# A change to a kernel

A Trainium2 kernel in Tile for eight cores. Each change is traced through the code before it is run; then its result is given, and at the end why.

## The inputs

From the reference program:

~~~python
kernel_name = 'mk_prb_d1_jaxref_r4_da2450'
~~~

The reference program's inputs, by name, type and shape, before any split over the cores:

~~~text
L0_attn_x: bfloat16 [32, 512, 256]
L0_attn_Wq: bfloat16 [256, 256]
L0_attn_bq: bfloat16 [256]
L0_attn_Wk: bfloat16 [256, 256]
L0_attn_bk: bfloat16 [256]
L0_attn_Wv: bfloat16 [256, 256]
L0_attn_bv: bfloat16 [256]
L0_attn_Wp: bfloat16 [256, 256]
L0_attn_bp: bfloat16 [256]
L0_attn_Wo: bfloat16 [256, 256]
L0_attn_bo: bfloat16 [256]
L0_attn_u: bfloat16 [1, 16, 1, 16]
L0_attn_v: bfloat16 [1, 16, 1, 16]
L0_ffn_gate_w: bfloat16 [256, 8]
L0_ffn_w1: bfloat16 [8, 256, 1024]
L0_ffn_w2: bfloat16 [8, 1024, 256]
~~~

## The kernel

This version passes the check below. Lines that stand in the diff are not repeated here, as marked.

~~~python
import numpy as np
import ml_dtypes
import concourse.bass as bass
from concourse import mybir
BF = mybir.dt.bfloat16
F32 = mybir.dt.float32
U16 = mybir.dt.uint16
ACTF = mybir.ActivationFunctionType
ALU = mybir.AluOpType
AX = mybir.AxisListType
NF = 44
KHI = 33
NR = 2 * NF - 1
NP = 88
EPS = 1e-5
def input_shard_spec():
    return {"L0_attn_x": (("core_a", "core_b", "hbm"), None, None)}
def _tables():
    idx = np.arange(128.0)
    w = 10000.0 ** (-2 * idx / 256)
    fr = np.concatenate([np.linspace(0, w[KHI], NF - KHI), w[:KHI]])
    mm = np.arange(512.0)
    E = np.concatenate([np.sin(mm[:, None] * w), np.cos(mm[:, None] * w)], 1)
    m = mm - 255.5
    B = np.concatenate([np.cos(m[:, None] * fr), np.sin(m[:, None] * fr[1:])], 1)
    M = np.linalg.lstsq(B, E, rcond=1e-13)[0]
    def tab(a):
        a = a[:, None] * fr
        return np.concatenate([np.cos(a), np.sin(a[:, 1:])], 1).T
    j = np.arange(512.0)
    EL = np.zeros((96, 512))
    EU = np.zeros((96, 512))
    EL[:NR] = tab(j - 0.5)
    EU[:NR] = tab(j - 512.5)
    EL[NP] = 1.0
    EU[NP + 1] = 1.0
    b = (j[None, :] - 256.0) * fr[:, None]
    CS = np.zeros((96, 2, 512))
    CS[:NF, 0] = np.cos(b)
    CS[NF:NR, 0] = np.cos(b[1:])
    CS[:NF, 1] = -np.sin(b)
    CS[NF:NR, 1] = np.sin(b[1:])
    MX = np.zeros((256, 194))
    MX[:, :NR] = M.T
    MX[:, 96 + 1:96 + NF] = M[NF:].T
    MX[:, 96 + NF:96 + NR] = M[1:NF].T
    em1 = np.concatenate([np.cos(-256.5 * fr), np.sin(-256.5 * fr[1:])])
    MX[:, 192] = M.T @ em1
    BPI = np.zeros((1, 194))
    BPI[0, 0] = 1.0
    BPI[0, 192] = 1.0
    return EL, EU, CS, MX, BPI
def _bf(a):
    return np.ascontiguousarray(a).astype(ml_dtypes.bfloat16)
def kernel(tc, ins, outs):
    nc = tc.nc
    PS = bass.MemoryType.PSUM
    DR = bass.MemoryType.DRAM
    out = outs[0]
    xin_d = ins["L0_attn_x"]
    EL, EU, CS, MX, BPI = _tables()
    p = np.arange(128)
    ident = np.eye(128)
    iota = np.tile(np.arange(128.0)[None], (128, 1))
    mxh = _bf(MX).astype(np.float64)
    mxl = MX - mxh
    mxp = np.zeros((128, 2, 2, 194))
    for d in range(2):
        mxp[:, d, 0] = mxh[128 * d:128 * d + 128]
        mxp[:, d, 1] = mxl[128 * d:128 * d + 128]
    hm = np.zeros((128, 2, 16))
    for hf in range(2):
        for r in range(128):
            hm[r, hf, hf * 8 + r // 16] = 1.0
    bpi = np.zeros((128, 194))
    bpi[0] = BPI[0]
    c16_np = np.concatenate(
        [ident, iota, mxp.reshape(128, -1), hm.reshape(128, -1), bpi], 1)
    O_ID, O_IO, O_MX = 0, 128, 256
# ... lines 80 to 90 stand in the diff
    mk_d = nc.inline_tensor(mask_np, name="umask")
    vec, act, pool, pe, sp = nc.vector, nc.scalar, nc.gpsimd, nc.tensor, nc.sync
    with (
        tc.tile_pool(name="keep", bufs=1) as keep,
        tc.tile_pool(name="dram", bufs=1, space=DR) as dram,
    ):
        x_sb = keep.tile([128, 16, 256], BF, name="x_sb")
        for b in range(4):
            sp.dma_start(out=x_sb[:, 4 * b:4 * b + 4, :],
# ... lines 100 to 106 stand in the diff
        id32 = c32[:, 0:128]
        def wload(name, n):
            t = keep.tile([128, 2, n], BF, name=name.lower() + "_w")
            act.dma_start(out=t[:], in_=ins["L0_" + name].rearrange("(c p) n -> p c n", p=128))
            return t
        gw = wload("ffn_gate_w", 8)
        wq = wload("attn_Wq", 256)
        wk = wload("attn_Wk", 256)
        wv = wload("attn_Wv", 256)
        wp = wload("attn_Wp", 256)
        wo = wload("attn_Wo", 256)
        cols_b = keep.tile([128, 5, 2], BF, name="cols_b")
        for i, nm in enumerate(["attn_bq", "attn_bk", "attn_bv"]):
            act.dma_start(out=cols_b[:, i, :], in_=ins["L0_" + nm].rearrange("(c p) -> p c", p=128))
        for i, nm in enumerate(["attn_u", "attn_v"]):
            act.dma_start(out=cols_b[:, 3 + i, :],
                          in_=ins["L0_" + nm].rearrange("a h b q -> (a h b q)").rearrange("(c p) -> p c", p=128))
# ... lines 124 to 159 stand in the diff
            tc.tile_pool(name="pps", bufs=3, space=PS) as pps,
            tc.tile_pool(name="pps1", bufs=1, space=PS) as pps1,
        ):
            cols = pro.tile([128, 5, 2], F32, name="cols")
            vec.tensor_copy(cols[:], cols_b[:])
            bqu = pro.tile([128, 2], F32, name="bqu")
            bqv = pro.tile([128, 2], F32, name="bqv")
# ... lines 167 to 199 stand in the diff
                    pe.matmul(zp[:, t, :], xT[:, d, t * 128:(t + 1) * 128], gw[:, d, :],
                              start=(d == 0), stop=(d == 1))
            gs = pps1.tile([128, 8], F32, name="gs", tag="m2")
            for d in range(2):
                pe.matmul(gs[:], ones[:], gw[:, d, :], start=(d == 0), stop=(d == 1))
            gss = pro.tile([128, 8], F32, name="gss")
            vec.tensor_copy(gss[:], gs[:])
            z = pro.tile([128, 16, 8], F32, name="z")
            B168 = [128, 16, 8]
            vec.tensor_tensor(z[:], mean[:].unsqueeze(2).broadcast_to(B168),
                              gss[:].unsqueeze(1).broadcast_to(B168), op=ALU.mult)
            vec.tensor_tensor(z[:], zp[:], z[:], op=ALU.subtract)
            vec.tensor_tensor(z[:], z[:], rstd[:].unsqueeze(2).broadcast_to(B168), op=ALU.mult)
            zm = pro.tile([128, 16], F32, name="zm")
            vec.tensor_reduce(zm[:], z[:], axis=AX.X, op=ALU.max)
            vec.tensor_tensor(z[:], z[:], zm[:].unsqueeze(2).broadcast_to(B168), op=ALU.subtract)
            act.activation(z[:], z[:], ACTF.Exp)
            zs = pro.tile([128, 16], F32, name="zs")
            vec.tensor_reduce(zs[:], z[:], axis=AX.X, op=ALU.add)
            zr = pro.tile([128, 16], F32, name="zr")
            vec.reciprocal(zr[:], zs[:])
            for b in range(4):
# ... lines 222 to 283 stand in the diff
            vec.tensor_copy(pr[:], ptp[:])
            wk_a = pro.tile([32, 512], F32, name="wk_a")
            vec.tensor_copy(wk_a[:], pr[:])
            m8 = None
            for r in range(16):
                m8 = prt.tile([32, 8], F32, name="m8")
                vec.max(m8[:], wk_a[:])
                if r < 15:
                    vec.match_replace(wk_a[:], m8[:], wk_a[:], -1.0)
            thr = pro.tile([32, 1], F32, name="thr")
            vec.tensor_copy(thr[:], m8[:, 7:8])
            gt = pro.tile([32, 512], F32, name="gt")
            cnt = pro.tile([32, 1], F32, name="cnt")
            vec.tensor_scalar(gt[:], pr[:], thr[:], 0.0, op0=ALU.is_gt, op1=ALU.add, accum_out=cnt[:])
            need = pro.tile([32, 1], F32, name="need")
            vec.tensor_scalar(need[:], cnt[:], -1.0, 128.0, op0=ALU.mult, op1=ALU.add)
            eq = pro.tile([32, 512], F32, name="eq")
            vec.tensor_scalar(eq[:], pr[:], thr[:], None, op0=ALU.is_equal)
            one_r = pro.tile([32, 512], F32, name="one_r")
            vec.memset(one_r[:], 1.0)
            ce = pro.tile([32, 512], F32, name="ce")
            vec.tensor_tensor_scan(ce[:], one_r[:], eq[:], 0.0, op0=ALU.mult, op1=ALU.add)
            vec.scalar_tensor_tensor(ce[:], ce[:], need[:], eq[:], op0=ALU.is_le, op1=ALU.mult)
            vec.tensor_tensor(gt[:], gt[:], ce[:], op=ALU.add)
            vec.tensor_tensor_scan(ce[:], one_r[:], gt[:], 0.0, op0=ALU.mult, op1=ALU.add)
            vec.tensor_tensor(ce[:], ce[:], gt[:], op=ALU.mult)
            pos = pro.tile([32, 512], F32, name="pos")
            vec.tensor_scalar(pos[:], ce[:], -1.0, None, op0=ALU.add)
            posb = pro.tile([32, 512], BF, name="posb")
# ... lines 313 to 393 stand in the diff
                    ga = psG.tile([96, 512], F32, name="ga", tag="ga")
# ... lines 395 to 502 stand in the diff
~~~

## The check

Each version is built for the chip and then run in the instruction-level simulator with its race detector on. The run must end, and the outputs must be finite and agree with the reference within bounds. A version can fail by a data race, a semaphore race, a deadlock, NaN or inf, wrong values, a read of memory that it has not written, or a refusal by the build. The simulator fills memory that was never written with NaN and refuses most reads of bytes that still belong to an earlier tile. Tile gives a tile its slot at its first write; tiles of one tag take their slots in the order in which the code first writes them, while other ready work may be reordered; a deadlock over slots is found when the kernel is built.

## Change 1, to the kernel above

~~~diff
--- before.py
+++ after.py
@@ -80,11 +80,10 @@
     O_HM = O_MX + 4 * 194
     O_BP = O_HM + 32
     c32_np = np.concatenate(
-        [ident, ((p // 16) % 2 == 0)[:, None], ((p // 16) % 2 == 1)[:, None], p[:, None]], 1
+        [ident, ((p // 16) % 2 == 0)[:, None], ((p // 16) % 2 == 1)[:, None], p[:, None], (p != 127)[:, None]], 1
     ).astype(np.float32)
     etab_np = np.concatenate([EL[:, None], EU[:, None], CS], 1)
-    mask_np = (p[:, None] > p[None, :127]).astype(np.uint16)
-    mask_np = np.ascontiguousarray(np.repeat(mask_np[:, None], 2, 1))
+    mask_np = np.ascontiguousarray((p[:, None] > p[None, :126] + 1).astype(np.uint16))
     c16_d = nc.inline_tensor(_bf(c16_np), name="c16")
     c32_d = nc.inline_tensor(np.ascontiguousarray(c32_np), name="c32")
     et_d = nc.inline_tensor(_bf(etab_np), name="etab")
@@ -100,7 +99,7 @@
                          in_=xin_d[b].rearrange("(t p) d -> p t d", p=128))
         c16 = keep.tile([128, c16_np.shape[1]], BF, name="c16t")
         act.dma_start(out=c16[:], in_=c16_d[:])
-        c32 = keep.tile([128, 131], F32, name="c32t")
+        c32 = keep.tile([128, 132], F32, name="c32t")
         act.dma_start(out=c32[:], in_=c32_d[:])
         idb = c16[:, O_ID:O_ID + 128]
         iot = c16[:, O_IO:O_IO + 128]
@@ -124,36 +123,42 @@
         brow = keep.tile([1, 2, 256], BF, name="brow")
         act.dma_start(out=brow[:, 0, :], in_=ins["L0_attn_bp"].rearrange("(a n) -> a n", a=1))
         act.dma_start(out=brow[:, 1, :], in_=ins["L0_attn_bo"].rearrange("(a n) -> a n", a=1))
-        umask = keep.tile([128, 2, 127], U16, name="umask_t")
+        umask = keep.tile([128, 126], U16, name="umask_t")
         act.dma_start(out=umask[:], in_=mk_d[:])
         cst = keep.tile([96, 2, 512], BF, name="cst")
         act.dma_start(out=cst[:], in_=et_d[:, 2:4, :])
+        NG = 8
         KL = [keep.tile([128, 4, 512], BF, name=f"KL{i}") for i in range(2)]
         KU = [keep.tile([128, 4, 512], BF, name=f"KU{i}") for i in range(2)]
-        GX = [keep.tile([128, 4, 514], BF, name=f"GX{i}") for i in range(2)]
+        GX = [keep.tile([128, 4, 514], BF, name=f"GX{i}") for i in range(NG)]
+        PT = [keep.tile([128, 8 + 2048], BF, name=f"PT{i}") for i in range(3)]
         for i in range(2):
             pool.memset(KL[i][96:128], 0.0)
             pool.memset(KU[i][96:128], 0.0)
-            pool.memset(GX[i][:], 0.0)
-            for h in range(4):
-                act.dma_start(out=KL[i][0:96, h, :], in_=et_d[:, 0, :])
-                act.dma_start(out=KU[i][0:96, h, :], in_=et_d[:, 1, :])
+        for i in range(NG):
+            pool.memset(GX[i][64:96], 0.0)
+            pool.memset(GX[i][96:128, :, 0:1], 0.0)
+        for i in range(3):
+            pool.memset(PT[i][:, 0:8], 0.0)
         xn = keep.tile([128, 16, 256], BF, name="xn")
         qvT = keep.tile([128, 2, 2048], BF, name="qvT")
         V = keep.tile([128, 16, 16, 17], BF, name="V")
+        EV = keep.tile([128, 16, 16, 17], BF, name="EV")
         h2 = keep.tile([128, 4, 8, 256], BF, name="h2")
         pT = keep.tile([128, 4, 4, 8], F32, name="pT")
         pTb = keep.tile([128, 4, 4, 8], BF, name="pTb")
         posT = keep.tile([128, 4, 32], F32, name="posT")
-        nS = keep.tile([128, 16, 16], F32, name="nS")
+        sdc = keep.tile([128, 16, 16], F32, name="sdc")
         ATz = keep.tile([128, 2, 2, 192], BF, name="ATz")
         bo_r = keep.tile([1, 256], BF, name="bo_r")
         ones = keep.tile([128, 128], BF, name="ones")
         vec.memset(ones[:], 1.0)
-        vec.memset(V[:, :, :, 16:17], 1.0)
+        pool.memset(V[:, :, :, 16:17], 1.0)
         qu_d = dram.tile([256, 2048], BF, name="qu_d")
         k_d = dram.tile([256, 2048], BF, name="k_d")
         pos_d = dram.tile([32, 512], BF, name="pos_d")
+        y_d = [dram.tile([128, 1024], BF, name=f"y_d{b}") for b in range(3)]
+        r_d = [dram.tile([8, 128 * 1024], BF, name=f"r_d{b}") for b in range(3)]
         with (
             tc.tile_pool(name="pro", bufs=1) as pro,
             tc.tile_pool(name="prt", bufs=3) as prt,
@@ -167,33 +172,36 @@
             vec.tensor_tensor(bqu[:], cols[:, 0, :], cols[:, 3, :], op=ALU.add)
             vec.tensor_tensor(bqv[:], cols[:, 0, :], cols[:, 4, :], op=ALU.add)
             mv = pro.tile([128, 16, 2], F32, name="mv")
-            for t in range(16):
-                st = prt.tile([128, 6], F32, name="st")
-                vec.bn_stats(st[:], x_sb[:, t, :])
-                vec.bn_aggr(mv[:, t, :], st[:])
-            sd = pro.tile([128, 16], F32, name="sd")
-            vec.tensor_scalar(sd[:], mv[:, :, 1], EPS, None, op0=ALU.add)
-            act.activation(sd[:], sd[:], ACTF.Sqrt)
+            mean = pro.tile([128, 16], F32, name="mean")
             rstd = pro.tile([128, 16], F32, name="rstd")
-            vec.reciprocal(rstd[:], sd[:])
-            mean = pro.tile([128, 16], F32, name="mean")
-            vec.tensor_copy(mean[:], mv[:, :, 0])
-            for t in range(16):
-                vec.tensor_scalar(xn[:, t, :], x_sb[:, t, :], mean[:, t:t + 1], rstd[:, t:t + 1],
-                                  op0=ALU.subtract, op1=ALU.mult)
             xT = pro.tile([128, 2, 2048], BF, name="xT")
             xnT = pro.tile([128, 2, 2048], BF, name="xnT")
-            for src, dst, eng in ((x_sb, xT, 0), (xn, xnT, 1)):
-                for b in range(4):
-                    for d in range(2):
-                        tp = pps.tile([128, 512], BF, name="tp", tag="tp")
-                        for t in range(4):
-                            pe.transpose(tp[:, t * 128:(t + 1) * 128],
-                                         src[:, 4 * b + t, d * 128:(d + 1) * 128], idb)
-                        if (b + d) % 2:
-                            vec.tensor_copy(dst[:, d, b * 512:(b + 1) * 512], tp[:])
-                        else:
-                            act.copy(dst[:, d, b * 512:(b + 1) * 512], tp[:])
+            def flip(src, dst, b, eng):
+                for d in range(2):
+                    tp = pps.tile([128, 512], BF, name="tp", tag="tp", bufs=2)
+                    for t in range(4):
+                        pe.transpose(tp[:, t * 128:(t + 1) * 128],
+                                     src[:, 4 * b + t, d * 128:(d + 1) * 128], idb)
+                    if eng == 0:
+                        vec.tensor_copy(dst[:, d, b * 512:(b + 1) * 512], tp[:])
+                    else:
+                        act.copy(dst[:, d, b * 512:(b + 1) * 512], tp[:])
+            for b in range(4):
+                bs = slice(4 * b, 4 * b + 4)
+                for t in range(4 * b, 4 * b + 4):
+                    st = prt.tile([128, 6], F32, name="st")
+                    vec.bn_stats(st[:], x_sb[:, t, :])
+                    vec.bn_aggr(mv[:, t, :], st[:])
+                sd = prt.tile([128, 4], F32, name="sd")
+                vec.tensor_scalar(sd[:], mv[:, bs, 1], EPS, None, op0=ALU.add)
+                act.activation(sd[:], sd[:], ACTF.Sqrt)
+                vec.reciprocal(rstd[:, bs], sd[:])
+                vec.tensor_copy(mean[:, bs], mv[:, bs, 0])
+                for t in range(4 * b, 4 * b + 4):
+                    vec.tensor_scalar(xn[:, t, :], x_sb[:, t, :], mean[:, t:t + 1], rstd[:, t:t + 1],
+                                      op0=ALU.subtract, op1=ALU.mult)
+                flip(x_sb, xT, b, 1)
+                flip(xn, xnT, b, 0)
             zp = pps1.tile([128, 16, 8], F32, name="zp", tag="m1")
             for t in range(16):
                 for d in range(2):
@@ -222,62 +230,7 @@
                 vec.tensor_tensor(pT[:, :, b, :], z[:, 4 * b:4 * b + 4, :],
                                   zr[:, 4 * b:4 * b + 4].unsqueeze(2).broadcast_to([128, 4, 8]), op=ALU.mult)
             vec.tensor_copy(pTb[:], pT[:])
-            for hf in range(2):
-                for c in range(4):
-                    pq = pps.tile([128, 512], F32, name="pq", tag="pq")
-                    for d in range(2):
-                        pe.matmul(pq[:], wq[:, d, hf * 128:(hf + 1) * 128], xnT[:, d, c * 512:(c + 1) * 512],
-                                  start=(d == 0), stop=(d == 1))
-                    qu = prt.tile([128, 512], BF, name="qu")
-                    act.activation(qu[:], pq[:], ACTF.Identity, bias=bqu[:, hf:hf + 1])
-                    vec.tensor_scalar(qvT[:, hf, c * 512:(c + 1) * 512], pq[:], bqv[:, hf:hf + 1], None, op0=ALU.add)
-                    sp.dma_start(out=qu_d[hf * 128:(hf + 1) * 128, c * 512:(c + 1) * 512], in_=qu[:])
-                    pk = pps.tile([128, 512], F32, name="pk", tag="pq")
-                    for d in range(2):
-                        pe.matmul(pk[:], wk[:, d, hf * 128:(hf + 1) * 128], xnT[:, d, c * 512:(c + 1) * 512],
-                                  start=(d == 0), stop=(d == 1))
-                    kk = prt.tile([128, 512], BF, name="kk")
-                    act.activation(kk[:], pk[:], ACTF.Identity, bias=cols[:, 1, hf:hf + 1])
-                    sp.dma_start(out=k_d[hf * 128:(hf + 1) * 128, c * 512:(c + 1) * 512], in_=kk[:])
-            for t in range(0, 16, 2):
-                pv = pps.tile([128, 2, 256], F32, name="pv", tag="pq")
-                for k in range(2):
-                    for d in range(2):
-                        pe.matmul(pv[:, k, :], xnT[:, d, (t + k) * 128:(t + k + 1) * 128], wv[:, d, :],
-                                  start=(d == 0), stop=(d == 1))
-                vec.tensor_copy(V[:, t:t + 2, :, 0:16], pv[:].rearrange("p k (h q) -> p k h q", q=16))
-            at_f = pro.tile([128, 2, 193], F32, name="at_f")
-            for hf in range(2):
-                pa = pps1.tile([128, 194], F32, name="pa", tag="m2")
-                n = 0
-                for d in range(2):
-                    for lo in range(2):
-                        o = O_MX + (d * 2 + lo) * 194
-                        pe.matmul(pa[:], wp[:, d, hf * 128:(hf + 1) * 128], c16[:, o:o + 194],
-                                  start=(n == 0), stop=False)
-                        n += 1
-                pe.matmul(pa[:], brow[0:1, 0, hf * 128:(hf + 1) * 128], c16[0:1, O_BP:O_BP + 194],
-                          start=False, stop=True)
-                vec.tensor_copy(at_f[:, hf, :], pa[:, 0:193])
-                for par in range(2):
-                    vec.tensor_scalar(ATz[:, hf, par, :], at_f[:, hf, 0:192], c32[:, 128 + par:129 + par], None,
-                                      op0=ALU.mult)
-            bd = pro.tile([128, 2, 16], BF, name="bd")
-            for hf in range(2):
-                vec.tensor_scalar(bd[:, hf, :], c16[:, O_HM + 16 * hf:O_HM + 16 * hf + 16],
-                                  at_f[:, hf, 192:193], None, op0=ALU.mult)
-            psn = pps1.tile([128, 16, 16], F32, name="psn", tag="m1")
-            for t in range(16):
-                for hf in range(2):
-                    pe.matmul(psn[:, t, :], qvT[:, hf, t * 128:(t + 1) * 128], bd[:, hf, :],
-                              start=(hf == 0), stop=(hf == 1))
-            vec.tensor_scalar(nS[:], psn[:], -1.0, None, op0=ALU.mult)
-            pb = pps1.tile([1, 256], F32, name="pb", tag="m2")
-            for d in range(2):
-                pe.matmul(pb[:], cols_b[:, 2, d:d + 1], wo[:, d, :], start=(d == 0), stop=False)
-            pe.matmul(pb[:], ones[0:1, 0:1], brow[0:1, 1, :], start=False, stop=True)
-            vec.tensor_copy(bo_r[:], pb[:])
-            ptp = pps1.tile([32, 512], F32, name="ptp", tag="m1")
+            ptp = pps1.tile([32, 512], F32, name="ptp", tag="m3")
             for t in range(4):
                 pe.transpose(ptp[:, t * 128:(t + 1) * 128], pT[:, t].rearrange("p b e -> p (b e)"), id32)
             pr = pro.tile([32, 512], F32, name="pr")
@@ -313,81 +266,92 @@
             vec.tensor_copy(posb[:], pos[:])
             sp.dma_start(out=pos_d[:], in_=posb[:])
             for t in range(4):
-                ptt = pps1.tile([128, 32], F32, name="ptt", tag="m2")
+                ptt = pps1.tile([128, 32], F32, name="ptt", tag="m3")
                 pe.transpose(ptt[:], pos[:, t * 128:(t + 1) * 128], id32[0:32, 0:32])
                 vec.tensor_copy(posT[:, t, :], ptt[:])
+            quT = pro.tile([128, 2, 2048], BF, name="quT")
+            kT = pro.tile([128, 2, 2048], BF, name="kT")
+            for c in range(4):
+                cs = slice(c * 512, (c + 1) * 512)
+                for hf in range(2):
+                    hs = slice(hf * 128, (hf + 1) * 128)
+                    pq = pps.tile([128, 512], F32, name="pq", tag="pq")
+                    for d in range(2):
+                        pe.matmul(pq[:], wq[:, d, hs], xnT[:, d, cs], start=(d == 0), stop=(d == 1))
+                    act.activation(quT[:, hf, cs], pq[:], ACTF.Identity, bias=bqu[:, hf:hf + 1])
+                    act.activation(qvT[:, hf, cs], pq[:], ACTF.Identity, bias=bqv[:, hf:hf + 1])
+                    pk = pps.tile([128, 512], F32, name="pk", tag="pq")
+                    for d in range(2):
+                        pe.matmul(pk[:], wk[:, d, hs], xnT[:, d, cs], start=(d == 0), stop=(d == 1))
+                    act.activation(kT[:, hf, cs], pk[:], ACTF.Identity, bias=cols[:, 1, hf:hf + 1])
+                    sp.dma_start(out=qu_d[hs, cs], in_=quT[:, hf, cs])
+                    sp.dma_start(out=k_d[hs, cs], in_=kT[:, hf, cs])
+            for t in range(0, 16, 2):
+                pv = pps.tile([128, 2, 256], F32, name="pv", tag="pq")
+                for k in range(2):
+                    for d in range(2):
+                        pe.matmul(pv[:, k, :], xnT[:, d, (t + k) * 128:(t + k + 1) * 128], wv[:, d, :],
+                                  start=(d == 0), stop=(d == 1))
+                act.copy(V[:, t:t + 2, :, 0:16], pv[:].rearrange("p k (h q) -> p k h q", q=16))
+            sp.dma_start(out=EV[0:127], in_=V[1:128])
+            sp.dma_start(out=EV[127:128, 0:15], in_=V[0:1, 1:16])
+            sp.dma_start(out=EV[127:128, 15:16], in_=V[0:1, 15:16])
+            prd = pro.tile([128, 2, 2048], BF, name="prd")
+            pool.memset(prd[:, :, 2047:2048], 0.0)
+            for hf in range(2):
+                pool.tensor_tensor(prd[:, hf, 0:2047], quT[:, hf, 0:2047], kT[:, hf, 1:2048], op=ALU.mult)
+            psn = pps1.tile([128, 16, 16], F32, name="psn", tag="m1")
+            for t in range(16):
+                for hf in range(2):
+                    pe.matmul(psn[:, t, :], prd[:, hf, t * 128:(t + 1) * 128],
+                              c16[:, O_HM + 16 * hf:O_HM + 16 * hf + 16],
+                              start=(hf == 0), stop=(hf == 1))
+            vec.tensor_copy(sdc[:], psn[:])
+            at_f = pro.tile([128, 2, 193], F32, name="at_f")
+            for hf in range(2):
+                pa = pps1.tile([128, 194], F32, name="pa", tag="m2")
+                n = 0
+                for d in range(2):
+                    for lo in range(2):
+                        o = O_MX + (d * 2 + lo) * 194
+                        pe.matmul(pa[:], wp[:, d, hf * 128:(hf + 1) * 128], c16[:, o:o + 194],
+                                  start=(n == 0), stop=False)
+                        n += 1
+                pe.matmul(pa[:], brow[0:1, 0, hf * 128:(hf + 1) * 128], c16[0:1, O_BP:O_BP + 194],
+                          start=False, stop=True)
+                vec.tensor_copy(at_f[:, hf, :], pa[:, 0:193])
+                for par in range(2):
+                    vec.tensor_scalar(ATz[:, hf, par, :], at_f[:, hf, 0:192], c32[:, 128 + par:129 + par], None,
+                                      op0=ALU.mult)
+            pb = pps1.tile([1, 256], F32, name="pb", tag="m2")
+            for d in range(2):
+                pe.matmul(pb[:], cols_b[:, 2, d:d + 1], wo[:, d, :], start=(d == 0), stop=False)
+            pe.matmul(pb[:], ones[0:1, 0:1], brow[0:1, 1, :], start=False, stop=True)
+            vec.tensor_copy(bo_r[:], pb[:])
         with (
-            tc.tile_pool(name="fw", bufs=2) as fw,
-            tc.tile_pool(name="fs", bufs=2) as fs,
-            tc.tile_pool(name="fps", bufs=2, space=PS) as fps,
-            tc.tile_pool(name="fph", bufs=3, space=PS) as fph,
-            tc.tile_pool(name="fpo", bufs=2, space=PS) as fpo,
-            tc.tile_pool(name="fpg", bufs=1, space=PS) as fpg,
+            tc.tile_pool(name="at", bufs=2) as at,
+            tc.tile_pool(name="psG", bufs=1, space=PS) as psG,
         ):
-            for e in range(8):
-                w1 = fw.tile([128, 2, 1024], BF, name="w1")
-                sp.dma_start(out=w1[:], in_=ins["L0_ffn_w1"][e].rearrange("(c p) n -> p c n", p=128))
-                w2 = fw.tile([128, 8, 256], BF, name="w2")
-                sp.dma_start(out=w2[:], in_=ins["L0_ffn_w2"][e].rearrange("(c p) n -> p c n", p=128))
-                sel = fs.tile([128, 4, 4, 128], BF, name="sel")
-                for b in range(4):
-                    for t in range(4):
-                        vec.tensor_scalar(sel[:, b, t, :], iot, posT[:, t, 8 * b + e:8 * b + e + 1], None,
-                                          op0=ALU.is_equal)
-                xi = fs.tile([128, 2, 512], BF, name="xi")
-                for d in range(2):
-                    px = fps.tile([128, 512], F32, name="px")
-                    for b in range(4):
-                        for t in range(4):
-                            pe.matmul(px[:, b * 128:(b + 1) * 128], xn[:, 4 * b + t, d * 128:(d + 1) * 128],
-                                      sel[:, b, t, :], start=(t == 0), stop=(t == 3))
-                    vec.tensor_copy(xi[:, d, :], px[:])
-                pg = fpg.tile([128, 4], F32, name="pg")
-                for b in range(4):
-                    for t in range(4):
-                        pe.matmul(pg[:, b:b + 1], sel[:, b, t, :], pTb[:, t, b, e:e + 1],
-                                  start=(t == 0), stop=(t == 3))
-                g = fs.tile([128, 4], F32, name="g")
-                vec.tensor_copy(g[:], pg[:])
-                hid = fs.tile([128, 8, 512], BF, name="hid")
-                for f in range(8):
-                    ph = fph.tile([128, 512], F32, name="ph")
-                    for d in range(2):
-                        pe.matmul(ph[:], w1[:, d, f * 128:(f + 1) * 128], xi[:, d, :],
-                                  start=(d == 0), stop=(d == 1))
-                    act.activation(hid[:, f, :], ph[:], ACTF.Gelu_apprx_tanh)
-                for b in range(4):
-                    po = fpo.tile([128, 256], F32, name="po")
-                    for f in range(8):
-                        pe.matmul(po[:], hid[:, f, b * 128:(b + 1) * 128], w2[:, f, :],
-                                  start=(f == 0), stop=(f == 7))
-                    vec.tensor_scalar(h2[:, b, e, :], po[:], g[:, b:b + 1], None, op0=ALU.mult)
-        with (
-            tc.tile_pool(name="rc", bufs=1) as rc,
-            tc.tile_pool(name="at", bufs=2) as at,
-            tc.tile_pool(name="at3", bufs=4) as at3,
-            tc.tile_pool(name="psS", bufs=2, space=PS) as psS,
-            tc.tile_pool(name="psU", bufs=1, space=PS) as psU,
-            tc.tile_pool(name="psG", bufs=2, space=PS) as psG,
-            tc.tile_pool(name="psA", bufs=1, space=PS) as psA,
-        ):
-            every = [rc.tile([128, 8, 4, 256], BF, name=f"ev{b}") for b in range(4)]
             steps = [(b, hg, hh) for b in range(4) for hg in range(4) for hh in range(4)]
+            N = len(steps)
             state = {}
-            def load_group(b, hg):
-                i = (b * 4 + hg) % 2
-                cs = slice(b * 512, (b + 1) * 512)
-                rs = slice(hg * 64, hg * 64 + 64)
-                ksrc = k_d[rs, cs].rearrange("(h q) t -> q h t", q=16)
-                qsrc = qu_d[rs, cs].rearrange("(h q) t -> q h t", q=16)
-                sp.dma_start(out=KL[i][96:112, :, :], in_=ksrc)
-                sp.dma_start(out=KU[i][112:128, :, :], in_=ksrc)
-                sp.dma_start(out=GX[i][96:112, :, 0:512], in_=qsrc)
-                sp.dma_start(out=GX[i][112:128, :, 1:513], in_=qsrc)
+            def load_q(g):
+                b, hg = divmod(g, 4)
+                gx = GX[g % NG]
+                qsrc = qu_d[hg * 64:hg * 64 + 64, b * 512:(b + 1) * 512].rearrange("(h q) t -> q h t", q=16)
+                sp.dma_start(out=gx[96:112, :, 0:512], in_=qsrc)
+                sp.dma_start(out=gx[112:128, :, 1:513], in_=qsrc)
+            def load_k(g):
+                b, hg = divmod(g, 4)
+                ksrc = k_d[hg * 64:hg * 64 + 64, b * 512:(b + 1) * 512].rearrange("(h q) t -> q h t", q=16)
+                sp.dma_start(out=KL[g % 2][96:112, :, :], in_=ksrc)
+                sp.dma_start(out=KU[g % 2][112:128, :, :], in_=ksrc)
             def stage_g(n):
                 b, hg, hh = steps[n]
                 h = hg * 4 + hh
-                i = (b * 4 + hg) % 2
+                gx = GX[(n // 4) % NG]
+                if hh == 0:
+                    load_q(n // 4)
                 hf, r0, par = h // 8, 32 * ((h % 8) // 2), h % 2
                 tt = at.tile([NP, 2, 512], BF, name="tt")
                 for wch in range(2):
@@ -395,108 +359,181 @@
                     pe.matmul(ga[:], ATz[r0:r0 + 32, hf, par, wch * 96:wch * 96 + 96],
                               qvT[r0:r0 + 32, hf, b * 512:(b + 1) * 512], start=True, stop=True)
                     vec.tensor_tensor(tt[:, wch, :], ga[0:NP, :], cst[0:NP, wch, :], op=ALU.mult)
-                pool.tensor_tensor(GX[i][0:NP, hh, 0:512], tt[:, 0, :], tt[:, 1, :], op=ALU.add)
-                dl = at.tile([128, 4, 128], BF, name="dl")
-                for t in range(4):
-                    vec.tensor_scalar(dl[:, t, :], idb, nS[:, 4 * b + t, h:h + 1], None, op0=ALU.mult)
-                state[n] = dict(dl=dl)
-            def stage_s(n):
-                b, hg, hh = steps[n]
-                i = (b * 4 + hg) % 2
-                kl, ku, gx = KL[i], KU[i], GX[i]
-                dl = state[n]["dl"]
-                pts = []
-                for tp in range(2):
-                    S = psS.tile([128, 2, 512], F32, name="S")
-                    U = psU.tile([128, 2, 128], F32, name="U")
-                    for k in range(2):
-                        t = 2 * tp + k
+                pool.tensor_tensor(gx[0:NP, hh, 0:512], tt[:, 0, :], tt[:, 1, :], op=ALU.add)
+            ng_done = 0
+            with (
+                tc.tile_pool(name="fw", bufs=2) as fw,
+                tc.tile_pool(name="fs", bufs=2) as fs,
+                tc.tile_pool(name="fps", bufs=1, space=PS) as fps,
+                tc.tile_pool(name="fph", bufs=3, space=PS) as fph,
+                tc.tile_pool(name="fpo", bufs=2, space=PS) as fpo,
+                tc.tile_pool(name="fpg", bufs=1, space=PS) as fpg,
+            ):
+                for i in range(2):
+                    for h in range(4):
+                        act.dma_start(out=KL[i][0:96, h, :], in_=et_d[:, 0, :])
+                        act.dma_start(out=KU[i][0:96, h, :], in_=et_d[:, 1, :])
+                for e in range(8):
+                    w1 = fw.tile([128, 2, 1024], BF, name="w1")
+                    sp.dma_start(out=w1[:], in_=ins["L0_ffn_w1"][e].rearrange("(c p) n -> p c n", p=128))
+                    w2 = fw.tile([128, 8, 256], BF, name="w2")
+                    sp.dma_start(out=w2[:], in_=ins["L0_ffn_w2"][e].rearrange("(c p) n -> p c n", p=128))
+                    sel = fs.tile([128, 4, 4, 128], BF, name="sel")
+                    for b in range(4):
+                        for t in range(4):
+                            vec.tensor_scalar(sel[:, b, t, :], iot, posT[:, t, 8 * b + e:8 * b + e + 1], None,
+                                              op0=ALU.is_equal)
+                    xi = fs.tile([128, 2, 512], BF, name="xi")
+                    for d in range(2):
+                        px = fps.tile([128, 512], F32, name="px")
+                        for b in range(4):
+                            for t in range(4):
+                                pe.matmul(px[:, b * 128:(b + 1) * 128], xn[:, 4 * b + t, d * 128:(d + 1) * 128],
+                                          sel[:, b, t, :], start=(t == 0), stop=(t == 3))
+                        act.copy(xi[:, d, :], px[:])
+                    pg = fpg.tile([128, 4], F32, name="pg")
+                    for b in range(4):
+                        for t in range(4):
+                            pe.matmul(pg[:, b:b + 1], sel[:, b, t, :], pTb[:, t, b, e:e + 1],
+                                      start=(t == 0), stop=(t == 3))
+                    g = fs.tile([128, 4], F32, name="g")
+                    vec.tensor_copy(g[:], pg[:])
+                    hid = fs.tile([128, 8, 512], BF, name="hid")
+                    for f in range(8):
+                        ph = fph.tile([128, 512], F32, name="ph")
+                        for d in range(2):
+                            pe.matmul(ph[:], w1[:, d, f * 128:(f + 1) * 128], xi[:, d, :],
+                                      start=(d == 0), stop=(d == 1))
+                        act.activation(hid[:, f, :], ph[:], ACTF.Gelu_apprx_tanh)
+                    for b in range(4):
+                        po = fpo.tile([128, 256], F32, name="po")
+                        for f in range(8):
+                            pe.matmul(po[:], hid[:, f, b * 128:(b + 1) * 128], w2[:, f, :],
+                                      start=(f == 0), stop=(f == 7))
+                        vec.tensor_scalar(h2[:, b, e, :], po[:], g[:, b:b + 1], None, op0=ALU.mult)
+                    for _ in range(4):
+                        if ng_done < 4 * NG:
+                            stage_g(ng_done)
+                            ng_done += 1
+            with (
+                tc.tile_pool(name="rc", bufs=1) as rc,
+                tc.tile_pool(name="psS", bufs=4, space=PS) as psS,
+                tc.tile_pool(name="psU", bufs=2, space=PS) as psU,
+                tc.tile_pool(name="psA", bufs=1, space=PS) as psA,
+            ):
+                every = rc.tile([128, 8, 4, 256], BF, name="ev3")
+                E = rc.tile([128, 16, 16], BF, name="E")
+                act.activation(E[:], sdc[:], ACTF.Exp, scale=0.25)
+                for b in range(4):
+                    vec.tensor_scalar(E[:, 4 * b + 3, :], E[:, 4 * b + 3, :], c32[:, 131:132], None, op0=ALU.mult)
+                for t in range(16):
+                    pool.tensor_tensor(EV[:, t], EV[:, t], E[:, t, :].unsqueeze(2).broadcast_to([128, 16, 17]),
+                                       op=ALU.mult)
+                def stage_u(n):
+                    b, hg, hh = steps[n]
+                    if hh == 0:
+                        load_k(n // 4)
+                    ku, gx = KU[(n // 4) % 2], GX[(n // 4) % NG]
+                    U = psU.tile([128, 4, 126], F32, name="U", tag="U")
+                    for t in range(4):
                         c = 128 * t
-                        klw = kl[:, hh, c:c + 128]
-                        kuw = ku[:, hh, c:c + 128]
-                        pe.matmul(U[:, k, 0:127], kuw, gx[:, hh, c + 1:c + 128], start=True, stop=False)
+                        pe.matmul(U[:, t, :], ku[:, hh, c:c + 128], gx[:, hh, c + 1:c + 127], start=True, stop=True)
+                    state["U", n] = U
+                def stage_s(n):
+                    b, hg, hh = steps[n]
+                    kl, ku, gx = KL[(n // 4) % 2], KU[(n // 4) % 2], GX[(n // 4) % NG]
+                    U = state.pop(("U", n))
+                    pt = PT[n % 3]
+                    for t in range(4):
+                        c = 128 * t
+                        S = psS.tile([128, 512], F32, name="S")
                         if t > 0:
-                            pe.matmul(S[:, k, 0:c], kuw, gx[:, hh, 1:c + 1], start=True, stop=False,
+                            pe.matmul(S[:, 0:c], ku[:, hh, c:c + 128], gx[:, hh, 1:c + 1], start=True, stop=False,
                                       skip_group_check=True)
-                        pe.matmul(S[:, k, c:512], klw, gx[:, hh, c:512], start=(t == 0), stop=True,
+                        pe.matmul(S[:, c:512], kl[:, hh, c:c + 128], gx[:, hh, c:512], start=(t == 0), stop=True,
                                   skip_group_check=True)
-                        pe.matmul(U[:, k, 0:127], idb, dl[:, t, 1:128], start=False, stop=True)
-                        if t > 0:
-                            pe.matmul(S[:, k, c - 1:c], idb, dl[:, t, 0:1], start=False, stop=True,
-                                      skip_group_check=True)
-                    sa = S[:, 0, 256 * tp:256 * tp + 127]
-                    diag = bass.AP(sa.tensor, sa.offset, [list(sa.ap[0]), [640, 2], [1, 127]])
-                    if tp == 0:
-                        pass
-                    vec.copy_predicated(diag, umask[:], U[:, :, 0:127])
-                    pt = at3.tile([128, 2, 512], BF, name="pt")
-                    act.activation(pt[:], S[:], ACTF.Exp, scale=0.25)
-                    pts.append(pt)
-                state[n]["pt"] = pts
-            def stage_o(n):
-                b, hg, hh = steps[n]
-                h = hg * 4 + hh
-                pts = state.pop(n)["pt"]
-                if hh == 0:
-                    state["av"] = psA.tile([128, 4, 4, 17], F32, name="av", tag="av")
-                av = state["av"]
-                for t in range(4):
+                        vec.copy_predicated(S[:, c:c + 126], umask[:], U[:, t, :])
+                        act.activation(pt[:, 8 + 512 * t:8 + 512 * t + 512], S[:], ACTF.Exp, scale=0.25)
+                    pa = pt[:, 7:7 + 129]
+                    dg = bass.AP(pa.tensor, pa.offset, [list(pa.ap[0]), [640, 4], [1, 129]])
+                    pool.affine_select(dg, dg, [[0, 4], [1, 129]], ALU.not_equal, 0.0, base=0, channel_multiplier=-1)
+                def stage_o(n):
+                    b, hg, hh = steps[n]
+                    h = hg * 4 + hh
+                    pt = PT[n % 3]
+                    if hh == 0:
+                        av = state["av"] = psA.tile([128, 4, 4, 17], F32, name="av", tag="av")
+                        for s in range(4):
+                            pe.matmul(av[:, s], idb, EV[:, 4 * b + s, 4 * hg:4 * hg + 4, :],
+                                      start=(s == 0), stop=False, skip_group_check=True)
+                    av = state["av"]
+                    for t in range(4):
+                        for s in range(4):
+                            o = 8 + 512 * t + 128 * s
+                            pe.matmul(av[:, s, hh, :], pt[:, o:o + 128], V[:, 4 * b + t, h, :],
+                                      start=False, stop=(t == 3), skip_group_check=True)
+                    if hh == 3:
+                        if hg == 0:
+                            state["ctx"] = rc.tile([128, 4, 256], BF, name="ctx", bufs=2)
+                        ctx = state["ctx"]
+                        rec = at.tile([128, 4, 4], F32, name="rec")
+                        vec.reciprocal(rec[:], av[:, :, :, 16])
+                        vec.tensor_tensor(
+                            ctx[:, :, hg * 64:hg * 64 + 64].rearrange("p s (h q) -> p s h q", q=16),
+                            av[:, :, :, 0:16], rec[:].unsqueeze(3).broadcast_to([128, 4, 4, 16]), op=ALU.mult)
+                        if hg == 3:
+                            stage_out(b, ctx)
+                def stage_out(b, ctx):
+                    pbc = rc.tile([128, 8, 512], BF, name="pbc", bufs=1)
+                    sp.dma_start(out=pbc[:], in_=pos_d[8 * b:8 * b + 8, :].rearrange("(a e) t -> a e t", a=1)
+                                 .broadcast_to([128, 8, 512]))
+                    selT = rc.tile([128, 8, 512], BF, name="selT", bufs=1)
+                    vec.tensor_scalar(selT[:], pbc[:], c32[:, 130:131], None, op0=ALU.is_equal)
+                    cT = rc.tile([128, 2, 512], BF, name="cT", bufs=2)
+                    for hf in range(2):
+                        tp = psU.tile([128, 512], BF, name="tpc", tag="U")
+                        for s in range(4):
+                            pe.transpose(tp[:, s * 128:(s + 1) * 128], ctx[:, s, hf * 128:(hf + 1) * 128], idb)
+                        act.copy(cT[:, hf, :], tp[:])
+                    y = rc.tile([128, 4, 256], BF, name="y", bufs=2)
                     for s in range(4):
-                        pe.matmul(av[:, s, hh, :], pts[t // 2][:, t % 2, s * 128:(s + 1) * 128],
-                                  V[:, 4 * b + t, h, :],
-                                  start=(hh == 0 and t == 0 and s == 0), stop=(t == 3),
-                                  skip_group_check=True)
-                if hh == 3:
-                    if hg == 0:
-                        state["ctx"] = at.tile([128, 4, 256], BF, name="ctx")
-                    ctx = state["ctx"]
-                    rec = at.tile([128, 4, 4], F32, name="rec")
-                    vec.reciprocal(rec[:], av[:, :, :, 16])
-                    vec.tensor_tensor(
-                        ctx[:, :, hg * 64:hg * 64 + 64].rearrange("p s (h q) -> p s h q", q=16),
-                        av[:, :, :, 0:16], rec[:].unsqueeze(3).broadcast_to([128, 4, 4, 16]), op=ALU.mult)
-                    if hg == 3:
-                        stage_out(b, ctx)
-            def stage_out(b, ctx):
-                pbc = at.tile([128, 8, 512], BF, name="pbc", bufs=1)
-                sp.dma_start(out=pbc[:], in_=pos_d[8 * b:8 * b + 8, :].rearrange("(a e) t -> a e t", a=1)
-                             .broadcast_to([128, 8, 512]))
-                selT = at.tile([128, 8, 512], BF, name="selT", bufs=1)
-                vec.tensor_scalar(selT[:], pbc[:], c32[:, 130:131], None, op0=ALU.is_equal)
-                cT = at.tile([128, 2, 512], BF, name="cT")
-                for hf in range(2):
-                    tp = psG.tile([128, 512], BF, name="tpc", tag="ga")
-                    for s in range(4):
-                        pe.transpose(tp[:, s * 128:(s + 1) * 128], ctx[:, s, hf * 128:(hf + 1) * 128], idb)
-                    act.copy(cT[:, hf, :], tp[:])
-                y = at.tile([128, 4, 256], BF, name="y")
-                for s in range(4):
-                    po = psG.tile([128, 256], F32, name="po2", tag="ga")
-                    for hf in range(2):
-                        pe.matmul(po[:], cT[:, hf, s * 128:(s + 1) * 128], wo[:, hf, :], start=(hf == 0), stop=False)
-                    pe.matmul(po[:], ones[0:1, :], bo_r[:], start=False, stop=False)
-                    for e in range(8):
-                        pe.matmul(po[:], selT[:, e, s * 128:(s + 1) * 128], h2[:, b, e, :], start=False, stop=(e == 7))
-                    vec.tensor_tensor(y[:, s, :], po[:], x_sb[:, 4 * b + s, :], op=ALU.add)
-                with tc.collective(replica_groups=[list(range(8))], shared_outs=[every[b][:]], sems=1) as cc:
-                    (recv,) = cc.sems
-                    cc.remote_dma_broadcast_einops(
-                        every[b][:].rearrange("p r t d -> p r (t d)"), y[:].rearrange("p t d -> p (t d)"),
-                        remote_sem=recv, repeat="R p f -> S p R f")
-                    cc.wait_inc(recv, 16, acquire=[every[b][:]])
-                ov = out.rearrange("(r b) (t p) d -> b p r t d", b=4, p=128)
-                for r in range(8):
-                    sp.dma_start(out=ov[b][:, r], in_=every[b][:, r])
-            N = len(steps)
-            load_group(0, 0)
-            stage_g(0)
-            for n in range(N):
-                if n % 4 == 0 and n + 4 < N:
-                    b2, hg2, _ = steps[n + 4]
-                    load_group(b2, hg2)
-                if n + 1 < N:
-                    stage_g(n + 1)
-                stage_s(n)
-                if n > 0:
-                    stage_o(n - 1)
-            stage_o(N - 1)
+                        po = psU.tile([128, 256], F32, name="po2", tag="U")
+                        for hf in range(2):
+                            pe.matmul(po[:], cT[:, hf, s * 128:(s + 1) * 128], wo[:, hf, :], start=(hf == 0),
+                                      stop=False)
+                        pe.matmul(po[:], ones[0:1, :], bo_r[:], start=False, stop=False)
+                        for e in range(8):
+                            pe.matmul(po[:], selT[:, e, s * 128:(s + 1) * 128], h2[:, b, e, :], start=False,
+                                      stop=(e == 7))
+                        vec.tensor_tensor(y[:, s, :], po[:], x_sb[:, 4 * b + s, :], op=ALU.add)
+                    if b < 3:
+                        sp.dma_start(out=y_d[b][:], in_=y[:].rearrange("p t d -> p (t d)"))
+                        with tc.collective(replica_groups=[list(range(8))], shared_outs=[r_d[b][:]], sems=1) as cc:
+                            (recv,) = cc.sems
+                            inc = cc.remote_dma_broadcast_einops(
+                                r_d[b][:].flatten(), y_d[b][:].flatten(), remote_sem=recv, repeat="R c -> S (R c)")
+                            cc.wait_inc(recv, inc, acquire=[r_d[b][:]])
+                        for r in range(8):
+                            sp.dma_start(out=out[4 * r + b].rearrange("(t p) d -> p t d", p=128),
+                                         in_=r_d[b][r].rearrange("(p t d) -> p t d", p=128, t=4))
+                        return
+                    with tc.collective(replica_groups=[list(range(8))], shared_outs=[every[:]], sems=1) as cc:
+                        (recv,) = cc.sems
+                        cc.remote_dma_broadcast_einops(
+                            every[:].rearrange("p r t d -> p r (t d)"), y[:].rearrange("p t d -> p (t d)"),
+                            remote_sem=recv, repeat="R p f -> S p R f")
+                        cc.wait_inc(recv, 16, acquire=[every[:]])
+                    ov = out.rearrange("(r b) (t p) d -> b p r t d", b=4, p=128)
+                    for r in range(8):
+                        sp.dma_start(out=ov[b][:, r], in_=every[:, r])
+                stage_u(0)
+                for n in range(N):
+                    if n + 4 * NG < N + 4 * NG and ng_done < N and ng_done <= n + 4 * NG - 4:
+                        stage_g(ng_done)
+                        ng_done += 1
+                    if n + 1 < N:
+                        stage_u(n + 1)
+                    stage_s(n)
+                    if n > 0:
+                        stage_o(n - 1)
+                stage_o(N - 1)
~~~

### Trace

1. Hunks in diff order.
 - Constants: `c32_np` gains a column `(p != 127)`; `mask_np` becomes [128,126] with `p > j + 1`.
 - `c32` tile becomes 132 wide.
 - Keep pool: `umask` [128,126]; `GX` grows from 2 to 8; new `PT` (3), `EV`, `sdc`; `nS` removed; DRAM `y_d`, `r_d`; partial memsets of GX.
 - Prologue: statistics per batch, `flip`, `tp` with bufs=2, tag `m3`; projections moved after routing; new `quT`, `kT`, `prd`, EV DMAs.
 - Experts: now inside `at`/`psG`, with `stage_g` interleaved.
 - Attention: `stage_u`, new `stage_s` and `stage_o`, `affine_select`; outputs of batches 0 to 2 go through DRAM collectives.

2. Shapes of constants. 128+1+1+1+1 = 132 matches the tile. Column 130 is still `p`, used by `selT`; 131 is the new flag. `umask` and its DMA source are both [128,126]. These close.

3. PSUM banks. Prologue: `tp` 2, `pq` 3, `m1`, `m2`, `m3` = 8. Experts: `psG` 1 + `fps` 1 + `fph` 3 + `fpo` 2 + `fpg` 1 = 8. Attention: `psG` 1 + `psS` 4 + `psU` 2 + `psA` 1 = 8. Each tile fits one bank: U is 4*126*4 = 2016 bytes, `av` 1088. No phase exceeds eight.

4. SBUF, bytes per partition. Visible keep tiles: GX 8*4112 = 32896, PT 12336, KL and KU 16384, h2 16384, V and EV 17408, x_sb, xn and qvT 24576, weights about 5150, the rest about 11000; near 136000. Prologue adds five 8192 tiles (40960), seven 2048 rows and small ones, about 59000: near 195000. The limit is about 208 KiB = 212992. Experts add about 49000, attention about 50000. Space closes with some 17 KiB spare.

5. GX partial memset: is a NaN byte read? Matmuls read all 128 rows, columns 0 to 511: `gx[:, hh, c:512]`, `gx[:, hh, 1:c+1]` (c at most 384), `gx[:, hh, c + 1:c + 127]` (up to 510). Rows 0..87 come from `pool.tensor_tensor(gx[0:NP, hh, 0:512]`. Rows 88..95 are zero from `GX[i][64:96]`. Rows 96..111 columns 0:512 come from the first DMA of `load_q`. Rows 112..127 columns 1:513 come from the second, and column 0 from `GX[i][96:128, :, 0:1]`. Every read byte is written. KL and KU rows 0:96 come from `et_d`, and 96:128 from memset then `load_k`.

6. Rotation of GX and KL. The expert loop runs 8*4 = 32 `stage_g`, groups 0..7 in GX[0..7]. Attention, n=0: `32 <= 0 + 28` is false. n=4: 32 <= 32, so `stage_g(32)` loads group 8 into GX[0]; the last reader of group 0 was `stage_s(3)` at n=3. Thereafter one per step, reaching 64 at n=35, far ahead of `stage_u`. `load_k(2)` happens in `stage_u(8)` at n=7, after group 0 left KL[0]. At n=3, `load_k(1)` touches index 1 while `stage_s(3)` reads index 0. Closed, and the orders are program orders that Tile turns into waits.

7. Relative shift. For key c+p and query c+j, the upper form belongs at j < p-1. `p > j + 1` says that, with U's column j taken from gx column c+1+j. Column 126 of the tile needs no predicate, since p at most 127 gives only the diagonal there. The diagonal j = p-1 keeps a lower-form finite score, then is replaced.

8. `affine_select`. `dg` starts at column 7, steps 640 four times, 129 wide: last column 7+1920+128 = 2055 < 2056. Element x of block t is query 128t + x - 1 of key block t (8+512t+128t+x-1). The test x - p not equal to 0 fails at x = p, query = key-1, and writes 0.0. For t=0, p=0 that is pad column 7, memset. PT is SBUF, legal for this engine. Block t>0, p=0 reaches query c-1, in the region that `ku` filled. Right cell in every case.

9. The replacement term. Does EV hold exp(score)*V[q+1]? `prd[q] = quT[q]*kT[q+1]`; column 2047 is memset. `psn` sums 16 rows per head through `hm`, so `sdc[p, t, h]` is the content score of query 128t+p with the next key. `E` is exp(0.25*sdc), zeroed at p=127 of tiles 4b+3, where the next key belongs to another batch. `EV[0:127]` is `V[1:128]`, `EV[127, 0:15]` is `V[0, 1:16]`, and `EV[127,15]` gets a finite stand-in. V's ones column is copied too, so column 16 of EV becomes E and enters the denominator. The identity matmul places row q on partition q of `av`, where `pt` matmuls also place queries. The position part of this cell was formerly cancelled through nS, so content alone agrees.

10. `av` accumulation bits. Only `s == 0` of the EV matmuls has start. The Trainium skill's PSUM page says such a matmul clears the bits over the whole 2 KiB bank and a later one without it overwrites where clear. So s=1..3 overwrite, and all `pt` matmuls (`start=False`) add. No second start falls in that bank while the group is open. In S, the t>0 `ku` part starts, then `kl` with start False overwrites columns c:512 whose bits are clear; at t=0 `kl` starts. U's four starts share a bank, but nothing accumulates there.

11. Operands. `copy_predicated` reads one PSUM data tensor U, an SBUF mask, and writes fp32 S: within the one-PSUM-input rule as regards named inputs. The Trainium skill does not say whether its kept elements count as a read; form and memories are those of the line it replaces. `pool` instructions touch only SBUF: `prd`, `quT`, `kT`, `EV`, `E`, `tt`, GX, PT, KL, KU, V. `act.copy` reads `pv` from PSUM.

12. Slots of tag `U`. At n: U(n+1) takes the second slot, `stage_s(n)` frees U(n). In `stage_out`, `tpc`, then `tpc`, then four `po2` need slots while U(n+1) stays live until `stage_s(n+1)`. Does that block? Slots come from a free pool, so the six tiles pass one after another through the freed slot, each released by `act.copy` or the `y` add. U(n+2) comes after. No cycle. `ctx` has two buffers; `av` one, released at `hh == 3` by the `rec` and `ctx` instructions.

13. Manual PT rotation: PT[n%3] is rewritten at n+3; `stage_o(n)` runs at n+1. Closed by tracked accesses.

14. DRAM collectives. `y_d[b]` takes `y` in order p, t, d; `r_d[b][r]` is read as `(p t d)`, and goes to `out[4 * r + b]` with `(t p) d`, the same map as `ov`. Each b has its own tiles, so no round reuses bytes. `cc.wait_inc(recv, inc, acquire=[r_d[b][:]])` precedes the output DMAs. Whether the call returns the count and accepts a flat DRAM pattern rests on the builder, not on a printed line; the pattern `R c -> S (R c)` is consistent with 8*131072 elements.

15. Remaining: per-batch `mean`, `rstd`, `xn` slices are written before `flip` reads that batch; `pos_d`, `posT` are written before the experts; `bd` and `nS` have no visible reader left.

16. No fault follows from the printed lines. The riskiest new access is the diagonal removal with its EV replacement, closed by `ALU.not_equal` at x = p and by the EV/E indices of step 9. The residual risk is the DRAM broadcast and its returned count. The forecast is a pass.

Verdict before the run: it passes the check (chance of passing: 77 in 100).

### Result

The version passed the check.

## Why change 1 passed

A near version read memory that it had not written, or went out of bounds:

~~~text
concourse.bass_interp.WorkerFailure: Worker process crashed during simulation: 1 (exit code 1), 2 (exit code 1), 3 (exit code 1), 4 (exit code 1), 5 (exit code 1), 6 (exit code 1), 7 (exit code 1), 8 (exit code 1)
Worker 1 raised RuntimeError: Attempt to read data for sbuf tensor GX0_137 (id: 23) accessed memory that's partially uninitialized
(The other workers' errors are in this exception's `raised`, and on stderr.)
~~~

From that version to this one:

~~~diff
--- before.py
+++ after.py
@@ -138,4 +138,5 @@
         for i in range(NG):
             pool.memset(GX[i][64:96], 0.0)
+            pool.memset(GX[i][96:128, :, 0:1], 0.0)
         for i in range(3):
             pool.memset(PT[i][:, 0:8], 0.0)
~~~

The place where the near version broke is column 0 of `GX`. The change replaces the full `pool.memset(GX[i][:], 0.0)` by partial ones. In `stage_s` at t = 0, `pe.matmul(S[:, c:512], kl[:, hh, c:c + 128], gx[:, hh, c:512], ...)` takes all 128 rows from column 0. Rows 0 to 87 come from the `pool.tensor_tensor` into `gx[0:NP, hh, 0:512]`, rows 88 to 95 from `GX[i][64:96]`, and rows 96 to 111 from the first DMA of `load_q`. The second DMA fills rows 112 to 127 only in columns 1 to 512, so their column 0 has one writer: `pool.memset(GX[i][96:128, :, 0:1], 0.0)`.

The near version lacks exactly that line, and its message names `GX0_137` as "partially uninitialized". Only the t = 0 `kl` matmuls read column 0, the first of them in program order in `stage_s(0)`: the `ku` reads begin at column 1 or later, and the `kl` reads of t > 0 at column 128 or later. `KL` rows 112 to 127 are zero, but the zero weights do not excuse the read. The rule, that unwritten bytes may as a rule not be read, comes from the check and the message. Later groups reuse the same buffer, and no later write touches those bytes, so one memset per buffer is enough.

The trace in hindsight. Step 5 decided it: it listed every row band of `GX` and named `GX[i][96:128, :, 0:1]` as the writer of column 0 in rows 112 to 127, the only line that separates the near version. Step 16 named the diagonal removal and EV as the riskiest access; the near run failed instead at the column 0 memset, which step 5 had covered. Step 14 left open whether the broadcast returns its count and accepts the flat DRAM pattern, and step 11 whether `copy_predicated` may take `U` and `S` both in PSUM; the pass settles that the builder and simulator accept these, not what a chip does.

To carry over. When a full memset of a matmul operand is cut down to bands, list for each row band who writes each column read, the edge column beside a shifted DMA above all. Zero weights on the other operand do not make an unwritten column safe to read in this check.
